# A change to a kernel

A Trainium2 kernel in raw Bass. Each change is traced through the code before it is run; then its result is given, and at the end why.

## The inputs

From the reference program:

~~~python
kernel_name = 'mk_flamingo_gated_d1_seqx_r4_b667d5'
~~~

The reference program's inputs, by name, type and shape:

~~~text
x: float32 [4, 512, 256]
ctx_1024: float32 [4, 1601, 256]
itok_BxS_0_511: int32 [4, 512]
g_xattn: float32 [1]
g_ffn: float32 [1]
L0_xattn_Wq: float32 [256, 256]
L0_xattn_Wkv: float32 [512, 256]
L0_xattn_Wo: float32 [256, 256]
L0_ffn_gate_w: float32 [8, 256]
L0_ffn_w1: float32 [8, 256, 1024]
L0_ffn_b1: float32 [8, 1024]
L0_ffn_w2: float32 [8, 1024, 256]
L0_ffn_b2: float32 [8, 256]
~~~

## The kernel

This version passes the check below. Parts that the changes do not touch are left out, as marked.

~~~python
from contextlib import ExitStack, nullcontext
import concourse.bass as bass
from concourse import mybir
P = 128
F32 = mybir.dt.float32
F16 = mybir.dt.float16
BF16 = mybir.dt.bfloat16
I32 = mybir.dt.int32
U8 = mybir.dt.uint8
U32 = mybir.dt.uint32
ALU = mybir.AluOpType
ACT = mybir.ActivationFunctionType
AX_X = mybir.AxisListType.X
HEADS, WIN, TOP_K = 16, 4, 2
# ... lines 15 to 18 left out
def flamingo_layer(nc, x, ctx_in, seg, g_xattn, g_ffn, Wq, Wkv, Wo, gate_w, w1, b1, w2, b2, out):
    B, S, D = x.shape
    CTX = ctx_in.shape[1]
    E, _, F = w1.shape
    T = B * S // P
    TPB = S // P
# ... lines 25 to 31 left out
    CTX_ROWS = CTX + WIN - 1
# ... lines 33 to 37 left out
    assert TPB == 4 and KC == 2 and FC == 8 and T == 16 and UNITS == 2 * T and D == 256
# ... lines 39 to 44 left out
    seg_tiles = seg.rearrange("b (t p) -> (b t) p", p=P)
# ... lines 46 to 49 left out
    xd_v = xd.rearrange("(t p) d -> t p d", p=P)
    xd_comb = xd.rearrange("(t p) d -> p t d", p=P)[:, :, D:XD]
    out_rows = out.rearrange("b s d -> (b s) d")
    out_v = out_rows.rearrange("(t p) d -> t p d", p=P)
    with ExitStack() as ctx:
        def sb(name, shape, dt):
            return ctx.enter_context(nc.sbuf_tensor(name, shape, dt))
        def sem(name):
            return ctx.enter_context(nc.semaphore(name))
        w_parts = sb("w_parts", [P, UNITS + 2, 2, UC], F16)
        xs = sb("xs", [P, T, D], F32)
        sel = sb("sel", [P, HOME, WIN, 2 * D], F32)
        WT = sb("WT", [P, 2, KC, D], F32)
# ... lines 63 to 69 stand in the diff
        aT = sb("aT", [P, KC, P], F32)
        x2 = sb("x2", [P, 2, D], F32)
        x2T = sb("x2T", [P, KC, P], F32)
        xsplit = sb("xsplit", [P, 3, 2 * D], F16)
        ident = sb("ident", [P, P], F32)
        ident16 = sb("ident16", [P, P], F16)
        not_ahead = sb("not_ahead", [P, P], F16)
        far_ahead = sb("far_ahead", [P, P], F16)
        ones16 = sb("ones16", [P, P], F16)
        sel0, sel1, sel2, sel3 = (sel[:, i, :, :].rearrange("p j c -> p (j c)") for i in range(HOME))
        iota_i = x2[:, 0, 0:P].bitcast(I32)
        iota = sb("iota", [P, P], F32)
        twice = sb("twice", [P, P, 2], F16)
# ... lines 83 to 93 left out
        tok_i = sb("tok_i", [P, T], I32)
        half = sb("half", [P, T], F32)
        segr_i = x2[0:T, 0, P:2 * P].bitcast(I32)
        segr = xn[0:T, 0, 0:P]
        segt = sb("segt", [P, T], F32)
        mask = sb("mask", [P, T, WIN], F32)
        win_f = sb("win_f", [P, T], F32)
        win_near = sb("win_near", [P, T], I32)
        win_all = sb("win_all", [P, T], I32)
        away_i = sb("away_i", [P, WIN], I32)
        away = sb("away", [P, WIN], F32)
        seg_top = sb("seg_top", [T, 1], F32)
        seg_max = sb("seg_max", [1, 1], F32)
        general_i = sb("general_i", [1, 1], I32)
# ... lines 108 to 116 left out
        prob = sb("prob", [P, 2, WIN, HEADS], F32)
        top = sb("top", [P, HEADS], F32)
        den = sb("den", [P, HEADS], F32)
        rden = sb("rden", [P, HEADS], F32)
        logit = sb("logit", [P, T, E], F32)
        last_places = w_parts[:, UNITS:UNITS + 2, :, :].rearrange("p u a c -> p (u a c)")
        early = w_parts[:, UNITS - 8:UNITS, :, :].rearrange("p u a c -> p (u a c)").bitcast(F32)
        wq_raw = early[:, 0:512].rearrange("p (o c) -> p o c", o=2)
        wo_raw = early[:, 512:1024].rearrange("p (o c) -> p o c", o=2)
        wkv_raw = early[:, 1024:2048].rearrange("p (o c) -> p o c", o=4)
        ctx0 = early[:, 2048:3072].rearrange("p (b d) -> p b d", b=B)
        WkvT = early[:, 3072:4096].rearrange("p (k c) -> p k c", k=KC)
        ctxT = early[:, 4096:5120].rearrange("p (b k c) -> p b k c", b=B, k=KC)
        kv_sb = early[:, 5120:7168].rearrange("p (b c) -> p b c", b=B)
        kv_g = early[:, 7168:7680]
        ctx_g = early[:, 7680:7936]
# ... lines 133 to 139 stand in the diff
        gate_raw = xsplit[0:E, 1, :].bitcast(F32)
        row_hot = sel0.bitcast(F16).rearrange("p (n r i) -> p n r i", r=P, i=2)
        col_tok = sel2.bitcast(F16)[:, 0:2 * T * NT].rearrange("p (n q i) -> p n q i", q=NT, i=2)
        flat_xnT = xnT[:, :, :].rearrange("p k c -> p (k c)")
        late_x2T = sel0[:, 1024:1536].rearrange("p (n k c) -> p n k c", n=2, k=KC)
        late_split = sel1[:, 1024:1792].bitcast(F16).rearrange("p (n c) -> p n c", n=3)
        spare = sel3
        def over(i, *dims, spare=spare):
            names = " ".join("abc"[:len(dims)])
            n = 1
            for d in dims:
                n *= d
            return spare[:, i:i + n].rearrange(f"p ({names}) -> p {names}", **dict(zip("abc", dims)))
# ... lines 153 to 171 left out
        order_i = sb("order_i", [P, E + 1], I32)
# ... lines 173 to 176 left out
        r_slot = sb("r_slot", [P, 2, T], I32)
        r_tile = sb("r_tile", [P, 2, T], I32)
# ... lines 179 to 197 left out
        slot_row = over(1740, NT).bitcast(I32)
        slot_w = over(1780, NT)
        tile_e = over(1860, NT).bitcast(I32)
        tile_p = over(1900, NT).bitcast(I32)
        tiles_i = sb("tiles_i", [P, 1], I32)
# ... lines 203 to 212 left out
        ps = ctx.enter_context(nc.psum_tensor("ps", [P, 8, 512], F32))
# ... lines 214 to 218 left out
        score = [ps[:, 5 + i, 0:WIN * HEADS].rearrange("p (j h) -> p j h", j=WIN) for i in range(2)]
        weight = [ps[:, 5 + i, 64:64 + WIN * HEADS].rearrange("p (j h) -> p j h", j=WIN) for i in range(2)]
        ps_o = ps[:, 7, :]
        ps_members = ps[:, 0, 0:E]
        ps_base = ps[:, 1, 0:P]
        ps_row = ps[:, 2, 256:256 + E]
        ps_pad = ps[:, 2, :]
        ps_span = ps[:, 6, :]
        ps_from = ps[:, 7, 256:512]
        ps_prev = ps[:, 7, 128:256]
        ps_list = ps[:, 7, :]
        ps_tile = ps[:, 3, :]
        kv_bank = [None, ps[:, 4, :], ps[:, 7, :], ps[:, 4, :]]
        kv_halves = [ps[:, 4, 0:D], ps[:, 5, 0:D]]
        ps_x16 = ps[:, 0, :].bitcast(F16)
        ps_h = [ps[:, 1:3, :].rearrange("p a c -> p (a c)"), ps[:, 3:5, :].rearrange("p a c -> p (a c)")]
        ps_y = [ps[:, 5, :], ps[:, 6, :]]
# ... lines 236 to 244 stand in the diff
            rt shifts_ok rt_exp comb_ok rt_ps b2_zeroed row_ps row_ok pad_hot_ok pad_ps pad_ok span_ps span_ok from_ps from_ok prev_ok tables list_ps tile_ps tile_ok prev_ps comb_in
            slot_w_ok gathered0 gathered1 gathered2 gathered3 xT_ps xT_ok h_ps silu_ok hhi_ok hlo_ok y_half y_ps y_low_ok y_ok scattered out_done""".split()
        s = {n: sem(n) for n in names}
        block = ctx.enter_context(nc.Block())
        def wait(eng, name, value):
            if not isinstance(value, int) or value > 0:
                eng.wait_ge(s[name], value)
        def slot(u):
            c = u % SLOTS
            if c < HOME:
                return sel[:, c, :, :]
            spot = 16 + 2 * (c - HOME)
            return w_parts[:, spot:spot + 2, :, :].rearrange("p u a c -> p (u a c)").bitcast(F32)\
                .rearrange("p (j c) -> p j c", j=WIN)
        def keys_of(u):
            return slot(u)[:, :, 0:D] if u else picked.rearrange("p (j c) -> p j c", j=WIN)
        def norm_group(u):
            return 1 if u < 1 else 2 if u < TPB else 3 if u < 2 * TPB else 4
# ... lines 263 to 277 left out
        def inverse(some):
            return r_rs[:, some].rearrange("p (t o) -> p t o", o=1).to_broadcast([P, some.stop - some.start, E])
# ... lines 280 to 285 left out
        def spread_mid(ap, n):
            return ap.rearrange("p (o c) -> p o c", o=1).to_broadcast([P, n, ap.shape[1]])
# ... lines 288 to 295 left out
                             for r in (rank, rank + 1)]
            before_, own = places
            return own * 4 + (j - 2), before_ * 4 + j if j < 2 else own * 4 + (j - 4)
        def flag(eng):
            eng.wait_ge(s["seg_flag"], 1)
            return eng.value_load(general_i[0:1, 0:1], min_val=0, max_val=1)
        def weights_in(eng, t):
            e, k = t // 2, t % 2
            rows = (w1_rows, w2_rows)[k]
            n = (D, F)[k]
            dst = w_parts[:, 2 * t + 2:2 * t + 4, :, :].rearrange("p u a c -> p (u a c)").bitcast(F32)\
                .rearrange("p (k n) -> p k n", k=n // P)
            eng.dma_start(dst, rows[e * n:e * n + n, :].rearrange("(k p) n -> p k n", p=P)).then_inc(s[f"w_in{k}"], 16)
# ... lines 309 to 315 stand in the diff
            def tokens_in(b):
                sp.dma_start(xs[:, TPB * b:TPB * b + TPB, :], x_v[:, TPB * b:TPB * b + TPB, :]).then_inc(s[f"x_in{b}"], 16)
            tokens_in(1)
            sp.dma_start(wo_raw, Wo.rearrange("(o p) c -> p o c", p=P)).then_inc(s["wo_in"], 16)
            tokens_in(2)
            def chunk(n, done, src, dst):
                sp.dma_start(ctx_g, ctx_rows[bass.ds(src, P), :]).then_inc(s["g_ctx"], 16)
                sp.wait_ge(s["g_kv"], n + 1)
                sp.dma_start(kv_all[bass.ds(dst, P), :], kv_g).then_inc(s["g_stored"], 16)
                wait(sp, "g_stored", done * 16 + 16)
                sp.sem_inc(s["unused"], 1)
            general = flag(sp)
            with sp.If(general > 0):
                with sp.Fori(0, B) as b:
                    with sp.Fori(0, CHUNKS) as c:
                        chunk(b * (CHUNKS + 1) + c, b * (CHUNKS + WIN) + c, b * CTX + c * P, b * CTX_ROWS + c * P)
                    chunk(b * (CHUNKS + 1) + CHUNKS, b * (CHUNKS + WIN) + CHUNKS, b * CTX + (CTX - P),
                          b * CTX_ROWS + (CTX - P))
                    for i in range(WIN - 1):
                        sp.dma_start(kv_all[bass.ds(b * CTX_ROWS + (CTX + i), 1), :], kv_g[P - 1:P, :])\
                            .then_inc(s["g_stored"], 16)
                    wait(sp, "g_stored", b * (16 * (CHUNKS + WIN)) + 16 * (CHUNKS + WIN))
                    sp.sem_inc(s["unused"], 1)
            def near_out(b):
                sp.wait_ge(s["kv_ok"], b + 2)
# ... lines 341 to 350 stand in the diff
            def step(t):
                now, added = tiles_in(t, 0, -2)
                if now and t % 2 == 0 and t < 14:
                    sp.wait_ge(s["kprod"], t + 1)
                    weights_in(sp, t // 2)
                if t in (1, 3):
                    near_out(2 + t // 2)
                if t == 3:
                    sp.wait_ge(s["b2_hi_ok"], 1)
                    sp.wait_ge(s["b2_lo_ok"], 2)
                    sp.dma_start(b2_split[0], b2_hi[:, :]).then_inc(s["b2_split_out"], 16)
                    sp.dma_start(b2_split[1], b2_lo[:, :]).then_inc(s["b2_split_out"], 16)
                if t == T + 1:
# ... lines 364 to 368 left out
                if t == 13:
                    for b in range(B):
                        sp.wait_ge(s[f"kv_out{b}"], 16)
                    sp.wait_ge(s["wT_ok"], 2)
                    sp.wait_ge(s["sel_in7"], 32)
# ... lines 374 to 383 left out
            sp.wait_ge(s["b2_split_out"], 32)
            sp.dma_start(b2_rows[0:2, :], b2_split.rearrange("i e n -> i (e n)")).then_inc(s["b2_rows_in"], 16)
# ... lines 386 to 394 left out
        def _(pool):
            pool.memset(ident[:, :], 0.0).then_inc(s["consts"], 1)
# ... lines 397 to 403 left out
            pool.affine_select(out=ident[:, :], in_=ident[:, :], compare_op=ALU.not_equal, fill=1.0, base=0,
# ... lines 405 to 415 left out
            def first_norms(n, some):
                pool.wait_ge(s["aggr1"], some.stop)
                pool.tensor_scalar(rstd1[:, some], mv1[:, some, 1], EPS, None, ALU.add).then_inc(s["var1"], 1)
                pool.wait_ge(s["var1"], 2 * n - 1)
                pool.tensor_tensor(rstd1[:, some], rstd1[:, some], half[:, some], ALU.pow).then_inc(s["rstd1_ok"], 1)
                pool.wait_ge(s["rstd1_ok"], n)
                pool.tensor_tensor(shift1[:, some], mv1[:, some, 0], rstd1[:, some], ALU.mult).then_inc(s["var1"], 1)
                pool.wait_ge(s["var1"], 2 * n)
                pool.tensor_scalar(shift1[:, some], shift1[:, some], -1.0, None, ALU.mult).then_inc(s["shift1_ok"], 1)
            pool.iota(away_i[:, :], pattern=[[-1, WIN]], base=0, channel_multiplier=1).then_inc(s["away_ok"], 1)
            pool.wait_ge(s["away_ok"], 1)
            pool.tensor_copy(away[:, :], away_i[:, :]).then_inc(s["away_ok"], 1)
            first_norms(1, slice(0, 1))
            pool.wait_ge(s["b2_hi_ok"], 1)
            pool.tensor_scalar(b2_raw[:, :], b2_raw[:, :], 16.0, None, ALU.mult).then_inc(s["b2_lo_ok"], 1)
            pool.wait_ge(s["b2_lo_ok"], 1)
            pool.tensor_tensor(b2_lo[:, :], b2_raw[:, :], b2_hi[:, :], ALU.subtract).then_inc(s["b2_lo_ok"], 1)
            first_norms(2, slice(1, TPB))
            pool.wait_ge(s["win_ok"], 1)
            general = flag(pool)
            with pool.If(general > 0):
                pool.wait_ge(s["g_stored"], 16 * B * (CHUNKS + WIN))
            def values(u):
                pool.wait_ge(s["prob_ok"], u + 1)
                if u == 0:
                    pool.wait_ge(s["sel_in0"], 16)
                v = slot(u)[:, :, D:2 * D].rearrange("p j (h d) -> p j h d", d=HD)
                pr = prob[:, u % 2, :, :].rearrange("p j (h o) -> p j h o", o=1).to_broadcast([P, WIN, HEADS, HD])
                pool.tensor_tensor(v, v, pr, ALU.mult).then_inc(s["v_ok"], 1)
            def norms(u, n):
# ... lines 446 to 448 left out
                pool.tensor_scalar(var2[:, 0:n], mv2[:, some, 1], EPS, X_SCALE ** -2, ALU.add, ALU.mult)\
# ... lines 450 to 459 left out
            def gather(first, last):
                with pool.If(general < 1):
                    for u in range(first, last):
                        if u >= TPB and u % TPB == 0:
                            pool.wait_ge(s[f"kv_out{u // TPB}"], 16)
                        wait(pool, "aT_ps", u - SLOTS + 1)
                        pool.indirect_dma_start(slot(u).rearrange("p j c -> p (j c)"), None, kv_near[u // TPB],
                                                bass.IndirectOffsetOnAxis(win_near[:, u:u + 1], 0))\
                            .then_inc(s[f"sel_in{u % SLOTS}"], 16)
                with pool.Else():
                    for u in range(first, last):
                        wait(pool, "aT_ps", u - SLOTS + 1)
                        pool.indirect_dma_start(slot(u).rearrange("p j c -> p (j c)"), None, kv_all,
                                                bass.IndirectOffsetOnAxis(win_all[:, u:u + 1], 0))\
                            .then_inc(s[f"sel_in{u % SLOTS}"], 16)
# ... lines 475 to 478 left out
            def shifts(some, found):
                pool.wait_ge(s["rt"], found)
                first = r_m8[:, some, 0:1].to_broadcast([P, some.stop - some.start, E])
                pool.tensor_tensor(r_tmp[:, some, :], logit[:, some, :], first, ALU.subtract).then_inc(s["shifts_ok"], 1)
            with pool.If(general < 1):
                pool.wait_ge(s["pick_ok"], 2)
                pool.sem_inc(s["sel_k"], 1)
                pool.wait_ge(s["kv_out0"], 16)
                for u in (1, 0):
                    pool.indirect_dma_start(slot(u).rearrange("p j c -> p (j c)"), None, kv_near[0],
                                            bass.IndirectOffsetOnAxis(win_near[:, u:u + 1], 0))\
                        .then_inc(s[f"sel_in{u}"], 16)
            with pool.Else():
                pool.indirect_dma_start(slot(0).rearrange("p j c -> p (j c)"), None, kv_all,
                                        bass.IndirectOffsetOnAxis(win_all[:, 0:1], 0)).then_inc(s["sel_in0"], 16)
                pool.wait_ge(s["sel_in0"], 16)
                pool.wait_ge(s["pick_ok"], 2)
# ... lines 496 to 510 stand in the diff
                elif t == 3:
                    gather(6, 8)
                elif 3 < t < T - 4:
                    gather(t + 4, t + 5)
                if 4 <= t < T - 2:
                    remainder(t - 4)
            values(T - 2)
            remainder(T - 6)
            norms(T - 4, 1)
            remainder(T - 5)
            norms(T - 3, 1)
            remainder(T - 4)
            norms(T - 2, 1)
            remainder(T - 3)
# ... lines 525 to 545 left out
            def moe(q, k, live):
# ... lines 547 to 560 left out
                if live(-1):
                    if q == 1:
                        pool.wait_ge(s["out_in"], 16 * T)
                    with filled(pool, tiles[0] if tiles else None, q - 1):
                        wait(pool, "scattered", q * 16 - 16)
                        pool.wait_ge(s["y_ok"], q)
                        pool.indirect_dma_start(out_rows, bass.IndirectOffsetOnAxis(slot_row[:, at(q - 1)], 0),
                                                y_sb[(k + 3) % 4], None, compute_op=ALU.add).then_inc(s["scattered"], 16)
# ... lines 569 to 572 left out
        def _(act):
            act.dma_start(ctx0[:, 0, :], ctx_first[:, 0, :]).then_inc(s["ctx_in0"], 16)
            act.dma_start(xs[:, 0:1, :], x_v[:, 0:1, :]).then_inc(s["x_first"], 16)
            act.dma_start(xs[:, 1:TPB, :], x_v[:, 1:TPB, :]).then_inc(s["x_in0"], 16)
            act.dma_start(b2_raw, b2).then_inc(s["b2_in"], 16)
# ... lines 578 to 582 left out
            act.wait_ge(s["b2_in"], 16)
            act.activation(b2_hi[:, :], b2_raw[:, :], ACT.Copy, scale=16.0).then_inc(s["b2_hi_ok"], 1)
# ... lines 585 to 589 left out
            def first_x(u):
                act.wait_ge(s["shift1_ok"], norm_group(u))
                wait(act, "xnT_ps", u - 1)
                act.activation(xn[:, u % 2, :], xs[:, u, :], ACT.Identity, scale=rstd1[:, u:u + 1],
                               bias=shift1[:, u:u + 1]).then_inc(s["xn_ok"], 1)
            def keys_or_values(h):
                act.wait_ge(s["kv_ps"], h + 1)
                act.activation(kv_sb[:, 0, D * h:D * h + D], kv_halves[h], ACT.Copy).then_inc(s["kv_ok"], 1)
# ... lines 598 to 602 left out
            act.wait_ge(s["kv_ok"], 2)
# ... lines 604 to 613 left out
            def keys_values(b):
                act.wait_ge(s["kv_ps"], b + 2)
                act.activation(kv_sb[:, b, :], kv_bank[b], ACT.Copy).then_inc(s["kv_ok"], 1)
            def first_turned(u):
                act.wait_ge(s["xnT_ps"], u + 1)
                wait(act, "q_ps", u)
                act.activation(xnT[:, :, :].rearrange("p k c -> p (k c)"), ps_t[:, 0:256], ACT.Copy)\
                    .then_inc(s["xnT_ok"], 1)
            def exponentials(t):
                act.wait_ge(s["shifted"], t + 1)
                act.activation(weight[t % 2].rearrange("p j h -> p (j h)"),
                               score[t % 2].rearrange("p j h -> p (j h)"), ACT.Exp,
                               scale=float(HD) ** -0.5).then_inc(s["exped"], 1)
# ... lines 627 to 659 left out
            def picks_kept(h):
                act.wait_ge(s["pick_ps"], h + 1)
                act.activation(picked[:, 512 * h:512 * h + 512], ps[:, 2 + h, :], ACT.Copy).then_inc(s["pick_ok"], 1)
            picks_kept(0)
            act.wait_ge(s["wT_ps"], 1)
            act.activation(WqT.rearrange("p k c -> p (k c)"), ps[:, 6, :], ACT.Copy).then_inc(s["wT_ok"], 1)
            first_turned(0)
            picks_kept(1)
            first_x(1)
            first_turned(1)
            act.wait_ge(s["ctxT_ps"], 2)
            act.activation(ctxT[:, 1:3, :, :].rearrange("p b k c -> p (b k c)"), ps[:, 7, :], ACT.Copy)\
                .then_inc(s["ctxT_ok"], 1)
            act.wait_ge(s["ctxT_ps"], 3)
            act.activation(ctxT[:, 3, :, :].rearrange("p k c -> p (k c)"), ps[:, 4, 0:256], ACT.Copy)\
                .then_inc(s["ctxT_ok"], 1)
            first_x(2)
            exponentials(0)
            keys_values(1)
            act.wait_ge(s["wT_ps"], 2)
            act.activation(WoT.rearrange("p k c -> p (k c)"), ps[:, 7, :], ACT.Copy).then_inc(s["wT_ok"], 1)
# ... lines 681 to 688 stand in the diff
                    .then_inc(s["small_T"], 1)
                act.activation(b1T[:, :], ps[:, 4, 64:64 + E * FC], ACT.Copy).then_inc(s["small_T"], 1)
            for t in range(1, T - 1):
                if t >= 5:
                    token_out(t - 5)
                if t + 3 < T:
                    first_x(t + 3)
                exponentials(t)
                if t >= 4:
                    second_x(t - 4)
                    first_half(t - 4)
                if t >= 1:
                    attended(t - 1)
# ... lines 702 to 789 left out
                    act.activation(e_from[:, :], ps_from[0:E, 0:1], ACT.Copy).then_inc(s["from_ok"], 1)
                    act.wait_ge(s["from_ok"], 1)
                    act.activation(e_prev[:, :], ones16[0:E, :], ACT.Copy, scale=e_from[:, 0:1]).then_inc(s["prev_ok"], 1)
            act.wait_ge(s["rt"], RT_LIST)
            tiles = tile_count(act)
            expert_steps(moe, 2, 0)
        @block.tensor
        def _(pe):
            def spin(n, bank=5):
                for _ in range(n):
                    pe.matmul(ps[:, bank, 0:P], ones16[:, :], ones16[:, :], start=True, stop=True)
            pe.wait_ge(s["consts"], 3)
            spin(28)
            pe.wait_ge(s["consts"], 8)
# ... lines 804 to 810 stand in the diff
                return mm
            pe.wait_ge(s["ctx_in0"], 16)
            context_turn(0, 0, 0).then_inc(s["ctxT_ps"], 1)
            spin(8)
            pe.wait_ge(s["wkv_in"], 16)
            for c in range(KC):
                for o in range(2):
                    mm = pe.transpose(ps[:, 2 + c, o * P:o * P + P], wkv_raw[:, o, c * P:c * P + P], ident[:, :])
            mm.then_inc(s["wkvT_ps"], 1)
            for c in range(KC):
                for o in range(2):
                    mm = pe.transpose(ps[:, 1, c * D + o * P:c * D + o * P + P], wkv_raw[:, 2 + o, c * P:c * P + P],
                                      ident[:, :])
            mm.then_inc(s["wkvT_ps"], 1)
            spin(4)
            def keys_values(b):
                pe.wait_ge(s["ctxT_ok"], 3 if b == 1 else (b + 1) // 2 + 1)
                if b == 3:
                    pe.wait_ge(s["kv_ok"], 3)
# ... lines 830 to 836 left out
                for c in range(KC):
                    mm = pe.matmul(kv_halves[h], ctxT[:, 0, c, :], WkvT[:, c, D * h:D * h + D],
                                   start=(c == 0), stop=(c == KC - 1))
                mm.then_inc(s["kv_ps"], 1)
            general = flag(pe)
            def chunk(n):
                pe.wait_ge(s["g_ctx"], n * 16 + 16)
                for c in range(KC):
                    mm = pe.transpose(ps[:, 6, P * c:P * c + P], ctx_g[:, c * P:c * P + P], ident[:, :])
                mm.then_inc(s["g_ctxT_ps"], 1)
                pe.wait_ge(s["g_ctxT"], n + 1)
                for c in range(KC):
                    mm = pe.matmul(ps[:, 5, :], ctxT_g[:, c, :], WkvT[:, c, :], start=(c == 0), stop=(c == KC - 1))
# ... lines 850 to 855 stand in the diff
            def weight_turn(raw, bank):
                for o in range(2):
                    for c in range(KC):
                        mm = pe.transpose(ps[:, bank, c * D + o * P:c * D + o * P + P], raw[:, o, c * P:c * P + P], ident[:, :])
                mm.then_inc(s["wT_ps"], 1)
            def picks(h):
                pe.wait_ge(s["kv_ok"], 1)
                pe.wait_ge(s["hot_ok"], 2 * h + 2)
                for j in (2 * h, 2 * h + 1):
                    mm = pe.matmul(ps[:, 2 + h, j % 2 * D:j % 2 * D + D], pick_hot[:, j, :], kv_sb[:, 0, 0:D],
                                   start=True, stop=True)
                mm.then_inc(s["pick_ps"], 1)
            def query(u):
                if u == 0:
                    pe.wait_ge(s["wT_ok"], 1)
                pe.wait_ge(s["xnT_ok"], u + 1)
                wait(pe, "kprod", u - 1)
                if u == 1:
                    pe.wait_ge(s["pick_ok"], 2)
                for c in range(KC):
                    mm = pe.matmul(ps_q[u % 2][:, 0:D], xnT[:, c, :], WqT[:, c, :], start=(c == 0), stop=(c == KC - 1))
                mm.then_inc(s["q_ps"], 1)
            def first_turn(u):
                pe.wait_ge(s["xn_ok"], u + 1)
                wait(pe, "xnT_ok", u)
                for c in range(KC):
                    mm = pe.transpose(ps_t[:, c * P:c * P + P], xn[:, u % 2, c * P:c * P + P], ident[:, :])
                mm.then_inc(s["xnT_ps"], 1)
            def values(u):
                wait(pe, "aT_ok", u)
                for c in range(KC):
                    if u < T - 1:
                        pe.wait_ge(s["v_ok"], u + 1)
                    else:
                        pe.wait_ge(s["v_ok_dve"], c + 1)
                    for j in range(WIN):
                        mm = pe.matmul(ps_a[:, c * P:c * P + P], slot(u)[:, j, D + c * P:D + c * P + P],
                                       ident[:, :], start=(j == 0), stop=(j == WIN - 1))
                mm.then_inc(s["aT_ps"], 1)
# ... lines 895 to 900 stand in the diff
            def second_turn(u):
                if u < T - 1:
                    pe.wait_ge(s["x2_ok"], u + 1)
                else:
                    pe.wait_ge(s["x2_last"], 1)
                if u == 0:
                    pe.wait_ge(s["small_T"], 2)
                if u < LATE:
                    wait(pe, "logit_ok", u)
                elif u == LATE:
                    pe.wait_ge(s["xnT_ok"], T)
                elif u == LATE + 1:
                    pe.wait_ge(s["kprod"], T)
                else:
                    pe.wait_ge(s["x2T_ok"], u - 1)
                for c in range(KC):
                    mm = pe.transpose(turned_at(u)[:, c * P:c * P + P], x2[:, u % 2, c * P:c * P + P], ident[:, :])
                mm.then_inc(s["x2T_ps"], 1)
            def logits(u):
                pe.wait_ge(s["x2T_ok"], u + 1)
                if u == LATE:
                    pe.wait_ge(s["kprod"], T - 1)
                elif u > LATE:
                    pe.wait_ge(s["logit_ok"], u - 1)
# ... lines 925 to 931 stand in the diff
            weight_turn(wq_raw, 6)
            first_turn(0)
            picks(1)
            query(0)
            pe.wait_ge(s["ctx_in1"], 16)
            pe.wait_ge(s["segt_ok"], 1)
            context_turn(1, 7, 0)
            context_turn(2, 7, 256).then_inc(s["ctxT_ps"], 1)
            context_turn(3, 4, 0).then_inc(s["ctxT_ps"], 1)
            first_turn(1)
            query(1)
            keys_values(1)
            pe.wait_ge(s["wo_in"], 16)
            weight_turn(wo_raw, 7)
            first_turn(2)
# ... lines 947 to 952 stand in the diff
                pe.wait_ge(s["kv_ok"], 5)
                for c in range(KC):
                    pe.transpose(ps[:, 4, c * E:c * E + E], gate_raw[:, c * P:c * P + P], ident[0:E, 0:E])
                pe.transpose(ps[:, 4, 64:64 + E * FC], b1_raw, ident[0:E * FC, 0:E * FC]).then_inc(s["small_ps"], 1)
            for t in range(1, T - 1):
                if t > 1:
                    query(t + 1)
                values(t - 1)
                if t + 2 < T:
                    first_turn(t + 2)
                if t >= 5:
                    logits(t - 5)
                outputs(t - 1)
# ... lines 966 to 982 left out
            spin(6)
            second_turn(T - 2)
            spin(8)
            logits(T - 2)
            spin(14)
            second_turn(T - 1)
            spin(8)
            logits(T - 1)
            spin(36)
# ... lines 992 to 1000 left out
            spin(48)
            pe.wait_ge(s["rt"], RT_FIRST)
            pe.matmul(ps_span[0:E, 0:1], r_first[0:1, :], ident[0:1, 0:1], start=True, stop=True)
            pe.matmul(ps_span[0:E, 1:2], r_first[0:1, :], ident[0:1, 0:1], start=True, stop=False)
            pe.matmul(ps_span[0:E, 1:2], r_tf[0:1, :], ident[0:1, 0:1], start=False, stop=True).then_inc(s["span_ps"], 1)
# ... lines 1006 to 1010 left out
            spin(8)
# ... lines 1012 to 1015 left out
            spin(8)
            pe.wait_ge(s["rt"], RT_ROWS)
            rows_into_list(0, 8)
            spin(4)
# ... lines 1020 to 1028 left out
            spin(2)
            pe.wait_ge(s["rt"], RT_ROWS + 3)
            rows_into_list(24, 2 * T).then_inc(s["list_ps"], 1)
            spin(72)
# ... lines 1033 to 1083 left out
            def moe(q, k, live):
# ... lines 1085 to 1088 left out
                if q == 0:
                    pe.wait_ge(s["rt"], RT_PREV)
                    pe.matmul(ps_from[0:E, 0:1], r_prev[0:1, :], ident[0:1, 0:1], start=True, stop=True)\
# ... lines 1092 to 1096 left out
                if q == 1:
                    pe.wait_ge(s["b2_rows_in"], 16)
# ... lines 1099 to 1119 left out
                else:
                    if q == -1:
                        spin(6)
# ... lines 1123 to 1145 left out
        def _(dve):
            v = nc.vector
            dve.wait_ge(s["consts"], 11)
            v.tensor_copy(ident16[:, :], ident[:, :]).then_inc(s["cast_consts"], 1)
            v.tensor_copy(iota[:, :], iota_i[:, :]).then_inc(s["cast_consts"], 1)
            v.tensor_copy(tok_f[:, :], tok_i[:, :]).then_inc(s["cast_consts"], 1)
            v.tensor_copy(twice[:, :, :], iota_i[:, :].rearrange("p (r o) -> p r o", o=1).to_broadcast([P, P, 2]))\
# ... lines 1153 to 1155 left out
            v.tensor_scalar(steps[:, :], iota[:, 0:T], float(P), None, ALU.mult).then_inc(s["cast_consts"], 1)
            v.tensor_tensor(eye[:, :, :], spread_mid(iota[:, 0:E], E),
                            iota[:, 0:E].rearrange("p (e o) -> p e o", o=1).to_broadcast([P, E, E]), ALU.is_equal)\
# ... lines 1159 to 1161 left out
            v.tensor_scalar(e_row[:, :], ones16[0:E, :], tok_f[0:E, 0:1], -1.0, ALU.mult, ALU.add)\
                .then_inc(s["cast_consts"], 1)
            v.tensor_scalar(row16[:, :], ones16[:, 0:E], tok_f[:, 0:1], -1.0, ALU.mult, ALU.add)\
                .then_inc(s["cast_consts"], 1)
            dve.wait_ge(s["seg_in"], 16)
            v.tensor_copy(segr[:, :], segr_i[:, :]).then_inc(s["seg_f"], 1)
            dve.wait_ge(s["seg_f"], 1)
            v.tensor_reduce(seg_top[:, :], segr[:, :], AX_X, ALU.max).then_inc(s["seg_top_ok"], 1)
# ... lines 1170 to 1172 left out
            for j in range(WIN):
                v.tensor_scalar(mask[:, :, j], segt[:, :], float(j), MASKED, ALU.is_lt, ALU.mult)
            v.tensor_scalar(win_f[:, :], segt[:, :], float(1 - WIN), 0.0, ALU.add, ALU.max).then_inc(s["segt_ok"], 1)
            def first_norm(first, last):
                for t in range(first, last):
                    v.bn_stats(st1[:, t, :], xs[:, t, :]).then_inc(s["stats1"], 1)
                for t in range(first, last):
                    dve.wait_ge(s["stats1"], t + 1)
                    v.bn_aggr(mv1[:, t, :], st1[:, t, :]).then_inc(s["aggr1"], 1)
            dve.wait_ge(s["x_first"], 16)
            first_norm(0, 1)
            dve.wait_ge(s["wkvT_ps"], 1)
            v.tensor_copy(WkvT[:, 1, 0:D], ps[:, 3, 0:D]).then_inc(s["wkvT_ok1"], 1)
            dve.wait_ge(s["segt_ok"], 2)
            v.tensor_scalar(win_near[:, :], win_f[:, :], float(P - WIN), None, ALU.min)
            for b in range(B):
                last = v.tensor_scalar(win_all[:, TPB * b:TPB * b + TPB], win_f[:, TPB * b:TPB * b + TPB],
                                       float(CTX - 1), float(b * CTX_ROWS), ALU.min, ALU.add)
            last.then_inc(s["win_ok"], 1)
            dve.wait_ge(s["seg_top_ps"], 1)
# ... lines 1193 to 1202 stand in the diff
                v.tensor_scalar(pick_hot[:, j, :], near_win, float(P - WIN), away[:, j:j + 1], ALU.min, ALU.is_equal)\
                    .then_inc(s["hot_ok"], 1)
            for b in range(2):
                dve.wait_ge(s[f"x_in{b}"], 16)
                first_norm(max(TPB * b, 1), TPB * b + TPB)
            def step(t):
                now, added = tiles_in(t, 0, -2)
                c, n = t % SLOTS, t % 2
                if now:
                    keys = keys_of(t)
                    dve.wait_ge(s["q_ps"], t + 1)
                    if t == 0:
                        dve.wait_ge(s["sel_k"], 1)
                    else:
                        dve.wait_ge(s[f"sel_in{c}"], 16 * (t // SLOTS + 1))
                    v.tensor_tensor(keys, keys, spread_mid(ps_q[n][:, 0:D], WIN), ALU.mult).then_inc(s["kprod"], 1)
                    dve.wait_ge(s["kprod"], t + 1)
                    if t == 0:
                        dve.wait_ge(s["kv_ok"], 2)
                    v.tensor_reduce(score[n], keys.rearrange("p j (h d) -> p j h d", d=HD), AX_X, ALU.add)\
                        .then_inc(s["scored"], 1)
                    dve.wait_ge(s["scored"], t + 1)
                    m = mask[:, t, :].rearrange("p (j o) -> p j o", o=1).to_broadcast([P, WIN, HEADS])
                    v.tensor_tensor(score[n], score[n], m, ALU.add).then_inc(s["masked"], 1)
# ... lines 1227 to 1230 left out
                    v.tensor_tensor(score[n], score[n], spread_mid(top[:, :], WIN), ALU.subtract)\
                        .then_inc(s["shifted"], 1)
                if t == 0:
                    dve.wait_ge(s["x_in2"], 16)
                    first_norm(2 * TPB, 3 * TPB)
                if added:
                    residual(t - 2)
                if now:
                    dve.wait_ge(s["exped"], t + 1)
                    wait(dve, "v_ok", t - 1)
                    v.tensor_reduce(den[:, :], weight[n].rearrange("p j h -> p h j"), AX_X, ALU.add)\
# ... lines 1242 to 1245 left out
                    v.tensor_tensor(prob[:, n, :, :], weight[n], spread_mid(rden[:, :], WIN), ALU.mult)\
                        .then_inc(s["prob_ok"], 1)
                if t == 0:
                    dve.wait_ge(s["x_in3"], 16)
                    first_norm(3 * TPB, T)
                if added:
                    second_moments(t - 2)
            def residual(u):
                if u == 0:
                    dve.wait_ge(s["gates_t"], 1)
                dve.wait_ge(s["o_ps"], u + 1)
                row = xs[:, u, :]
                v.scalar_tensor_tensor(out=row, in0=ps_o[:, 0:D], scalar=tanh_g[:, 0:1], in1=row,
                                       op0=ALU.mult, op1=ALU.add).then_inc(s["x1_ok"], 1)
# ... lines 1260 to 1268 left out
            for c in range(KC):
                part_v = slot(T - 1)[:, :, D + c * P:D + c * P + P].rearrange("p j (h d) -> p j h d", d=HD)
                pr = prob[:, (T - 1) % 2, :, c * HEADS // 2:c * HEADS // 2 + HEADS // 2]\
                    .rearrange("p j (h o) -> p j h o", o=1).to_broadcast([P, WIN, HEADS // 2, HD])
# ... lines 1273 to 1275 left out
            v.tensor_scalar(gate2[:, :], tanh_g[:, 1:2], W_UNSCALE * W_SCALE, None, ALU.mult)
# ... lines 1277 to 1281 left out
            def by_expert(ap):
                return ap.rearrange("p (t o) -> p t o", o=1).to_broadcast([P, ap.shape[1], E])
# ... lines 1284 to 1292 left out
            def chosen(some):
                n = some.stop - some.start
                found = r_i8[:, some, 0:2].rearrange("p t (a o) -> p a t o", o=1).to_broadcast([P, 2, n, E])
                numbers = experts.rearrange("p (a t e) -> p a t e", a=1, t=1).to_broadcast([P, 2, n, E])
                link(v.tensor_tensor(r_oh[:, :, some, :], found, numbers, ALU.is_equal))
                link(v.tensor_tensor(r_m16[:, some, :], r_oh[:, 0, some, :], r_oh[:, 1, some, :], ALU.add))
# ... lines 1299 to 1314 left out
            link(v.tensor_reduce(r_sum[:, early], r_ex[:, early, :], AX_X, ALU.add))
# ... lines 1316 to 1323 left out
            link(v.tensor_tensor_scan(r_cum[:, :, :].rearrange("p e t -> p (e t)"), r_go[:, :, :].rearrange("p e t -> p (e t)"),
                                      r_members, 0.0, ALU.mult, ALU.add))
            assert done[0] == RT_CUM
            dve.wait_ge(s["rt_exp"], 2)
            link(v.tensor_reduce(r_sum[:, late], r_ex[:, late, :], AX_X, ALU.add))
# ... lines 1329 to 1331 left out
            link(v.tensor_tensor(r_full[:, :, :], ps_members.rearrange("p (e o) -> p e o", o=1).to_broadcast([P, E, T]),
                                 spread_mid(steps[:, :], E), ALU.is_gt))
            link(v.tensor_reduce(r_tf[:, :], r_full[:, :, :], AX_X, ALU.add))
            link(v.scalar_tensor_tensor(out=r_key[:, :], in0=r_tf[:, :], scalar=float(E), in1=iota[:, 0:E],
                                        op0=ALU.mult, op1=ALU.subtract))
            own_key = r_key[:, :].rearrange("p (e o) -> p e o", o=1).to_broadcast([P, E, E])
            link(v.tensor_tensor(r_more[:, :, :], spread_mid(r_key[:, :], E), own_key, ALU.is_gt))
            link(v.tensor_reduce(r_rank[:, :], r_more[:, :, :], AX_X, ALU.add))
            link(v.tensor_tensor(r_more[:, :, :], r_more[:, :, :], spread_mid(r_tf[:, :], E), ALU.mult))
            link(v.tensor_reduce(r_first[:, :], r_more[:, :, :], AX_X, ALU.add))
            assert done[0] == RT_FIRST
            dve.wait_ge(s["rt_ps"], 2)
            link(v.scalar_tensor_tensor(out=r_from[:, :, :], in0=spread_mid(r_first[:, :], T), scalar=float(P),
                                        in1=ps_base.rearrange("p (t e) -> p t e", e=E), op0=ALU.mult, op1=ALU.add))
# ... lines 1346 to 1348 left out
            with nc.allow_low_precision(reason="one whole number below 8192 and zeros"):
                link(v.tensor_reduce(r_slot[:, :, :], r_at[:, :, :, :], AX_X, ALU.add))
# ... lines 1351 to 1354 left out
            link(v.scalar_tensor_tensor(out=r_row[:, :], in0=tile_of, scalar=-float(P), in1=slots,
                                        op0=ALU.mult, op1=ALU.add))
# ... lines 1357 to 1363 left out
            def spread_pairs(ap, n):
                return ap.rearrange("p (n o i) -> p n o i", o=1, i=2).to_broadcast([P, ap.shape[1] // 2, n, 2])
            def over_pairs(n, width):
                return twice[:, 0:width, :].rearrange("p (o r) i -> p o r i", o=1).to_broadcast([P, n, width, 2])
# ... lines 1368 to 1387 left out
            ranks = iota[:, 0:E].rearrange("p (r o) -> p r o", o=1).to_broadcast([P, E, E])
            link(v.tensor_tensor(r_by[:, :, :], spread_mid(r_rank[:, :], E), ranks, ALU.is_equal))
            link(v.tensor_tensor(r_by[:, :, :], r_by[:, :, :], spread_mid(iota[:, 1:E + 1], E), ALU.mult))
            with nc.allow_low_precision(reason="one small whole number and zeros"):
                link(v.tensor_reduce(order_i[:, 1:E + 1], r_by[:, :, :], AX_X, ALU.add))
# ... lines 1393 to 1398 left out
            link(v.tensor_tensor(l_pad[:, :], l_pad[:, :], l_tile[:, 0:NT], ALU.add))
            link(v.scalar_tensor_tensor(out=l_pad[:, :], in0=listed, scalar=0.5, in1=l_pad[:, :],
                                        op0=ALU.is_lt, op1=ALU.mult))
            link(v.scalar_tensor_tensor(out=slot_row[:, :], in0=listed, scalar=-1.0, in1=l_pad[:, :],
                                        op0=ALU.add, op1=ALU.add))
            assert done[0] == RT_SLOT
            link(v.tensor_tensor(r_end[:, :], r_first[:, :], r_tf[:, :], ALU.add))
# ... lines 1406 to 1409 left out
            def experts_above():
                link(v.tensor_scalar(r_key[:, :], r_rank[:, :], -1.0, None, ALU.add))
                above = r_key[:, :].rearrange("p (e o) -> p e o", o=1).to_broadcast([P, E, E])
                link(v.tensor_tensor(r_by[:, :, :], spread_mid(r_rank[:, :], E), above, ALU.is_equal))
                link(v.tensor_tensor(r_by[:, :, :], r_by[:, :, :], spread_mid(iota[:, 1:E + 1], E), ALU.mult))
                link(v.tensor_reduce(r_prev[:, :], r_by[:, :, :], AX_X, ALU.add))
# ... lines 1416 to 1463 left out
            def rows_out(q, k, m):
                with filled(dve, tiles, q - 1):
# ... lines 1466 to 1471 left out
                    v.scalar_tensor_tensor(out=y_sb[(k + 3) % 4], in0=ps_y[m][:, 0:D], scalar=slot_w[:, at(q - 1)],
                                           in1=y_low[m], op0=ALU.mult, op1=ALU.add).then_inc(s["y_ok"], 1)
# ... lines 1474 to 1479 left out
_INS = ["x", "ctx_1024", "itok_BxS_0_511", "g_xattn", "g_ffn", "L0_xattn_Wq", "L0_xattn_Wkv", "L0_xattn_Wo",
# ... lines 1481 to 1497 left out
~~~

## The check

Each version is built for the chip and then run in the instruction-level simulator with its race detector on. The run must end, and the outputs must be finite and agree with the reference within bounds. A version can fail by a data race, a semaphore race, a deadlock, NaN or inf, wrong values, a read of memory that it has not written, or a refusal by the build. The simulator fills memory that was never written with NaN and refuses most reads of bytes that still belong to an earlier tile.

## Change 1, to the kernel above

~~~diff
--- before.py
+++ after.py
@@ -63,7 +63,7 @@
         WqT, WoT = WT[:, 0, :, :], WT[:, 1, :, :]
         gateT = sb("gateT", [P, KC, E], F32)
         b1T = sb("b1T", [P, E * FC], F32)
-        gates = sb("gates", [P, 2], F32)
+        gates = sb("gates", [1, 2], F32)
         tanh_g = sb("tanh_g", [P, 2], F32)
         xn = sb("xn", [P, 2, D], F32)
         xnT = sb("xnT", [P, KC, P], F32)
@@ -133,7 +133,6 @@
         ctxT_g = early[:, 7936:8192].rearrange("p (k c) -> p k c", k=KC)
         picking = w_parts[:, 0:2, :, :].rearrange("p u a c -> p (u a c)").bitcast(F32)
         pick_hot = picking[:, 0:WIN * P].rearrange("p (j t) -> p j t", j=WIN)
-        near_seg = picking[:, 512:512 + P].bitcast(I32)
         near_win = picking[:, 640:640 + P]
         picked = picking[:, 768:768 + WIN * D]
         b1_raw = xsplit[0:E * FC, 0, 0:2 * P].bitcast(F32)
@@ -236,9 +235,9 @@
         names = """unused x_first x_in0 x_in1 x_in2 x_in3 seg_in wkv_in ctx_in0 ctx_in1 wraw_in wo_in small_in w_in0 w_in1 consts cast_consts
             seg_f seg_top_ok seg_top_ps segt_ps segt_ok seg_max_ok seg_flag win_ok
             wkvT_ps wkvT_ok0 wkvT_ok1 ctxT_ps ctxT_ok kv_ps kv_ok kv_out0 kv_out1 kv_out2 kv_out3
-            wT_ps wT_ok small_ps small_T gates_t b2_in b2_hi_ok b2_lo_ok b2_rows_in b2_split_out
+            wT_ps wT_ok small_ps small_T gates_ps gates_t b2_in b2_hi_ok b2_lo_ok b2_rows_in b2_split_out
             g_ctx g_ctxT_ps g_ctxT g_kv_ps g_kv g_stored
-            stats1 aggr1 var1 rstd1_ok shift1_ok xn_ok xnT_ps xnT_ok q_ps near_in away_ok near_f near_w hot_ok pick_ps pick_ok sel_k sel_in0 sel_in1 sel_in2 sel_in3 sel_in4 sel_in5 sel_in6 sel_in7
+            stats1 aggr1 var1 rstd1_ok shift1_ok xn_ok xnT_ps xnT_ok q_ps away_ok near_w hot_ok pick_ps pick_ok sel_k sel_in0 sel_in1 sel_in2 sel_in3 sel_in4 sel_in5 sel_in6 sel_in7
             kprod scored masked topped shifted exped summed inverted prob_ok v_ok v_ok_dve aT_ps aT_ok o_ps
             x1_ok stats2 aggr2 var2_ok rstd2_ok shift2_ok x2_ok x2_last x2hi_ok xsplit_ok xd_out0 xd_out1 xd_out2 x2T_ps x2T_ok logit_ps logit_ok
             w_hi_ok w_lo_ok out_in
@@ -309,7 +308,6 @@
         @block.sync
         def _(sp):
             sp.dma_start(segr_i[:, :], seg_tiles).then_inc(s["seg_in"], 16)
-            sp.dma_start(near_seg, seg_tiles[0:1, :].to_broadcast([P, P])).then_inc(s["near_in"], 16)
             sp.dma_start(wkv_raw, Wkv.rearrange("(o p) c -> p o c", p=P)).then_inc(s["wkv_in"], 16)
             sp.dma_start(wq_raw, Wq.rearrange("(o p) c -> p o c", p=P)).then_inc(s["wraw_in"], 16)
             sp.dma_start(ctx0[:, 1:B, :], ctx_first[:, 1:B, :]).then_inc(s["ctx_in1"], 16)
@@ -341,10 +339,8 @@
                 sp.dma_start(kv_near[b], kv_sb[:, b, :]).then_inc(s[f"kv_out{b}"], 16)
             sp.wait_ge(s["kv_out0"], 16)
             tokens_in(3)
-            sp.dma_start(gates[:, 0:1], g_xattn.rearrange("(o n) -> o n", o=1).to_broadcast([P, 1]))\
-                .then_inc(s["small_in"], 16)
-            sp.dma_start(gates[:, 1:2], g_ffn.rearrange("(o n) -> o n", o=1).to_broadcast([P, 1]))\
-                .then_inc(s["small_in"], 16)
+            sp.dma_start(gates[:, 0:1], g_xattn.rearrange("(o n) -> o n", o=1)).then_inc(s["small_in"], 16)
+            sp.dma_start(gates[:, 1:2], g_ffn.rearrange("(o n) -> o n", o=1)).then_inc(s["small_in"], 16)
             sp.dma_start(b1_raw, b1.rearrange("e (c p) -> (e c) p", p=P)).then_inc(s["small_in"], 16)
             sp.dma_start(gate_raw, gate_w).then_inc(s["small_in"], 16)
             near_out(1)
@@ -496,15 +492,15 @@
                 pool.tensor_scalar(keys_of(0), slot(0)[:, :, 0:D], 1.0, None, ALU.mult).then_inc(s["sel_k"], 1)
                 pool.indirect_dma_start(slot(1).rearrange("p j c -> p (j c)"), None, kv_all,
                                         bass.IndirectOffsetOnAxis(win_all[:, 1:2], 0)).then_inc(s["sel_in1"], 16)
+            gather(2, TPB)
             first_norms(3, slice(TPB, 2 * TPB))
-            gather(2, 3)
             for t in range(T - 1):
                 if t >= 1:
                     values(t - 1)
                 if t >= 4 and t % 2 == 0:
                     norms(t - 4, 2)
                 if t == 1:
-                    gather(3, 5)
+                    gather(4, 5)
                     first_norms(4, slice(2 * TPB, T))
                 elif t == 2:
                     gather(5, 6)
@@ -681,8 +677,8 @@
             first_turned(2)
             first_x(3)
             keys_values(2)
-            act.wait_ge(s["small_in"], 64)
-            act.activation(tanh_g[:, :], gates[:, :], ACT.Tanh).then_inc(s["gates_t"], 1)
+            act.wait_ge(s["gates_ps"], 1)
+            act.activation(tanh_g[:, :], ps[:, 7, 0:2], ACT.Tanh).then_inc(s["gates_t"], 1)
             def small_turned():
                 act.wait_ge(s["small_ps"], 1)
                 act.activation(gateT[:, :, :].rearrange("p k c -> p (k c)"), ps[:, 4, 0:KC * E], ACT.Copy)\
@@ -804,7 +800,9 @@
             pe.wait_ge(s["seg_f"], 1)
             pe.transpose(ps[:, 7, 0:T], segr[:, :], ident[0:T, 0:T]).then_inc(s["segt_ps"], 1)
             pe.wait_ge(s["seg_top_ok"], 1)
-            pe.transpose(ps[0:1, 6, 0:T], seg_top[:, :], ident[0:T, 0:T]).then_inc(s["seg_top_ps"], 1)
+            pe.transpose(ps[0:1, 6, 0:T], seg_top[:, :], ident[0:T, 0:T])
+            pe.matmul(ps[:, 6, P:2 * P], ident[0:1, 0:1].to_broadcast([1, P]), segr[0:1, :], start=True, stop=True)\
+                .then_inc(s["seg_top_ps"], 1)
             def context_turn(b, bank, first):
                 for c in range(KC):
                     mm = pe.transpose(ps[:, bank, first + c * P:first + c * P + P], ctx0[:, b, c * P:c * P + P], ident[:, :])
@@ -850,6 +848,7 @@
                 mm.then_inc(s["g_kv_ps"], 1)
             with pe.If(general > 0):
                 pe.wait_ge(s["kv_ok"], 2)
+                pe.wait_ge(s["near_w"], 1)
                 with pe.Fori(0, B * (CHUNKS + 1)) as n:
                     chunk(n)
                 pe.wait_ge(s["g_kv"], B * (CHUNKS + 1))
@@ -895,6 +894,8 @@
             def outputs(u):
                 pe.wait_ge(s["aT_ok"], u + 1)
                 wait(pe, "x1_ok", u)
+                if u == 0:
+                    pe.wait_ge(s["gates_t"], 1)
                 for c in range(KC):
                     mm = pe.matmul(ps_o[:, 0:D], aT[:, c, :], WoT[:, c, :], start=(c == 0), stop=(c == KC - 1))
                 mm.then_inc(s["o_ps"], 1)
@@ -925,7 +926,7 @@
                 for c in range(KC):
                     mm = pe.matmul(logits_at(u), x2T_at(u)[:, c, :], gateT[:, c, :], start=(c == 0), stop=(c == KC - 1))
                 mm.then_inc(s["logit_ps"], 1)
-            spin(6, 0)
+            spin(12, 0)
             picks(0)
             pe.wait_ge(s["seg_max_ok"], 1)
             pe.wait_ge(s["wraw_in"], 16)
@@ -947,6 +948,10 @@
             pe.wait_ge(s["wT_ok"], 2)
             keys_values(2)
             query(2)
+            pe.wait_ge(s["small_in"], 64)
+            pe.wait_ge(s["kv_ok"], 4)
+            pe.matmul(ps[:, 7, 0:2], ident[0:1, 0:1].to_broadcast([1, P]), gates[0:1, :], start=True, stop=True)\
+                .then_inc(s["gates_ps"], 1)
             pe.wait_ge(s["kv_ok"], 4)
             def small_turn():
                 pe.wait_ge(s["small_in"], 64)
@@ -1193,10 +1198,8 @@
             v.tensor_reduce(seg_max[:, :], ps[0:1, 6, 0:T], AX_X, ALU.max).then_inc(s["seg_max_ok"], 1)
             dve.wait_ge(s["seg_max_ok"], 1)
             v.tensor_scalar(general_i[:, :], seg_max[:, :], float(P), None, ALU.is_ge).then_inc(s["seg_flag"], 1)
-            dve.wait_ge(s["near_in"], 16)
-            v.tensor_copy(near_win, near_seg).then_inc(s["near_f"], 1)
-            dve.wait_ge(s["near_f"], 1)
-            v.tensor_scalar(near_win, near_win, float(1 - WIN), 0.0, ALU.add, ALU.max).then_inc(s["near_w"], 1)
+            dve.wait_ge(s["seg_top_ps"], 1)
+            v.tensor_scalar(near_win, ps[:, 6, P:2 * P], float(1 - WIN), 0.0, ALU.add, ALU.max).then_inc(s["near_w"], 1)
             dve.wait_ge(s["near_w"], 1)
             dve.wait_ge(s["away_ok"], 2)
             for j in range(WIN):
~~~

### Trace

1. Hunks in order.
 - `gates` becomes [1, 2].
 - `near_seg` is dropped from `picking`.
 - Semaphores `near_in` and `near_f` go; `gates_ps` comes.
 - SP loses the broadcast load of `near_seg`; the two gate loads now write one row.
 - Pool issues `gather(2, TPB)` (units 2 and 3) before `first_norms(3, ...)`; at t = 1 only unit 4 remains.
 - Act takes tanh from `ps[:, 7, 0:2]` after `gates_ps`.
 - PE adds a K = 1 matmul into bank 6 columns 128:256, and `seg_top_ps` moves onto it.
 - PE's general branch waits for `near_w`; `outputs(0)` waits for `gates_t`; `spin(6, 0)` becomes `spin(12, 0)`; a K = 1 matmul writes bank 7 columns 0:2.
 - DVE builds `near_win` from bank 6.

2. Gate loads. `gates[:, 0:1]` is now [1, 1], and the source `rearrange("(o n) -> o n", o=1)` of a one-element gate is [1, 1]. Four loads still add 4 x 16 = 64 to `small_in`, and the only printed waits on it ask for 64, the full sum. Reading row 0 only, `gates[0:1, :]`, touches exactly the bytes that were loaded, after `pe.wait_ge(s["small_in"], 64)`. This closes.

3. Operands of the two new matmuls. Stationary: `ident[0:1, 0:1].to_broadcast([1, P])`, one partition, 128 columns of step 0, value 1.0. Moving: `segr[0:1, :]` (128 columns) and `gates[0:1, :]` (2 columns), both fp32 from partition 0. Outputs are [128, 128] and [128, 2] fp32, each in one bank. The product puts the moving row on every partition, exactly what the broadcast loads delivered. The step range in the Trainium skill's TensorE page concerns fast weight load, which excludes fp32, and its range includes 0. The partition comes from dim 0 and the broadcast lies in the free dim, as the SBUF page requires. `ident` is written before: PE has passed `consts` >= 8, and the neighbouring transposes read the same bytes.

4. Values of `near_win`. Previously it held int segment numbers of tile 0, cast to fp32. `segr` row 0 is the same tile-0 row cast by `v.tensor_copy(segr[:, :], segr_i[:, :])`, with PE waiting `seg_f` 1. Multiplying by 1.0 keeps small whole numbers. The add and max then follow as before, and `pick_hot` waits `near_w` 1. One PSUM input to VectorE and an fp32 SBUF output are legal.

5. Does the bank 6 matmul spoil the maximum in `ps[0:1, 6, 0:T]`? With `start=True` only bits of the bank are cleared, not data (the Trainium skill's PSUM page), and columns 128:256 do not meet 0:16. Nothing accumulates there. `seg_top_ps` sits on the later matmul; matmuls complete in program order by the TensorE page, so a count of 1 covers the transpose too. DVE reads both only after that count, hence no bank collision with these writes.

6. Who writes bank 6 next? PE between: banks 0, 5, 2, 3, 1, then key halves in 4 and 5, then bank 0. The non-general path reaches bank 6 with `weight_turn(wq_raw, 6)`, after `picks(0)`, which waits `hot_ok` >= 2. `hot_ok` is incremented by DVE after `dve.wait_ge(s["near_w"], 1)`, so the bank 6 read is finished. `seg_max_ok` covers the other read. In the general path `chunk` transposes into bank 6 earlier; the added `pe.wait_ge(s["near_w"], 1)` covers it. Can that wait hang? PE has already passed `seg_flag`, and after that DVE waits only for `seg_top_ps` before `near_w`, which PE issued before. No cycle.

7. Write after read on `segr`. It lies in `xn[0:T, 0, 0:P]`, and `first_x(0)` on Act overwrites it. `shift1_ok` >= 1 leads back through `aggr1` to DVE before its `seg_top_ps` wait, so that alone does not order the new PE read. Is another order present? Where `first_x(0)` is called, and the five lines before its definition, are left out. PE issues `ctxT_ps`, `wkvT_ps` and `kv_ps` after the new matmul, so any Act wait on one of these ahead of the call covers it. Context and weight copies must come from PSUM before the key matmuls, and the definition of `keys_or_values` stands just after `first_x`, with `kv_ok` 2 awaited soon. DVE prints only `WkvT[:, 1, 0:D]` among those copies. An Act copy of `ctxT` before the call is likely, but not printed. This remains the one residual doubt, with no printed line showing a race.

8. Bank 7 for the gates. `weight_turn(wo_raw, 7)` is copied out by `wT_ok` 2, which PE waits for; `keys_values(2)` writes bank 7. `kv_ok` counts: halves give 1 and 2, b = 1 gives 3, b = 2 gives 4. PE waits `kv_ok` >= 4 before the gate matmul, so Act's read is complete. Act then waits `gates_ps` and reads. The next printed writer is `outputs(0)` into `ps_o`, and it now waits `gates_t` 1. `values(0)` comes before it into `ps_a`, whose bank is left out; `keys_values(3)` uses bank 4. `ps_a` sharing bank 7 would make `values` of a later unit collide with DVE's read of `ps_o` in `residual`, which nothing printed in `values` holds apart. Query and `ps_t` results are already live across the whole-bank writes to bank 7, so they are elsewhere.

9. Deadlock over the gates. Act in `keys_values(2)` needs `kv_ps` 4, issued by PE before `query(2)`. `query(2)` needs `xnT_ok` 3 and `kprod` 1. Act's `first_turned(2)` precedes its wait on `gates_ps`, and `kprod` 1 from DVE needs `q_ps` 1 and `sel_k`, neither behind the gates. SP issues the four small loads after its `seg_flag` wait (in the general path also after its chunk loop) and after `kv_out0`, and before `near_out(1)`, so `small_in` needs nothing that lies behind the gates. `gates_t` follows from `gates_ps` directly on Act, before its loop. PE reaches `outputs(0)` later. The chain ends.

10. Gathers. Units 2 and 3 go to `slot(2)` and `slot(3)`, home places in `sel`; the `aT_ps` values are negative and skipped. `kv_out0` 16 (or `g_stored`) and `win_ok` are already awaited on Pool. `sel_in2` and `sel_in3` get 16 each, matching DVE's `16 * (t // SLOTS + 1)`. The trips are 2-3, then 4 at t = 1, 5 at t = 2, 6-7 at t = 3, 8 at t = 4: each once. Is something early alive in `sel3`? Printed views there (`over`, `slot_row`, `tile_e`) serve the routing at the end; lines 153 to 171 are left out and no printed early writer names that place.

11. Removed names. No printed line still waits on `near_in` or `near_f`, nor reads `near_seg`. `spin(12, 0)` writes bank 0 only, after the key matmuls consumed `ctxT`; it only takes time. SBUF does not grow.

12. Weighing. No certain fault stands. The riskiest access is the new PE read of `segr` before `first_x(0)` rewrites it, closed if Act has waited for any later PE count, which the copies before the key matmuls make likely. Next is bank 7, closed by `kv_ok` 4 and `gates_t`, and bank 6, closed by `hot_ok` and `near_w`. The added waits match precisely the new hazards. The forecast is a pass.

Verdict before the run: it passes the check (chance of passing: 85 in 100).

### Result

The version passed the check.

## Why change 1 passed

A near version failed with a data race:

~~~text
PsumBankConflict: PSUM bank conflict (core 0): PE WRITE(ps) and the earlier Activation READ(ps) both use PSUM bank 0, partitions 0-31, and nothing orders them: the earlier instruction is Activation instruction #29 and engine PE is only synchronized with Activation instructions through #28.
Prior Instruction I-1891 : ACT Activation wait:S[gates_ps]>=1 out=[dt.float32@tanh_g_set:[[2, 128], [1, 2]]] in=[dt.float32@ps_set+256:[[4096, 128], [1, 2]], 0, 1, 0] func=ActivationFunctionType.Tanh  update:S[gates_t]++1
[cut]
~~~

From that version to this one:

~~~diff
--- before.py
+++ after.py
@@ -679,5 +679,5 @@
             keys_values(2)
             act.wait_ge(s["gates_ps"], 1)
-            act.activation(tanh_g[:, :], ps[:, 0, 256:258], ACT.Tanh).then_inc(s["gates_t"], 1)
+            act.activation(tanh_g[:, :], ps[:, 7, 0:2], ACT.Tanh).then_inc(s["gates_t"], 1)
             def small_turned():
                 act.wait_ge(s["small_ps"], 1)
@@ -849,4 +849,5 @@
             with pe.If(general > 0):
                 pe.wait_ge(s["kv_ok"], 2)
+                pe.wait_ge(s["near_w"], 1)
                 with pe.Fori(0, B * (CHUNKS + 1)) as n:
                     chunk(n)
@@ -894,4 +895,6 @@
                 pe.wait_ge(s["aT_ok"], u + 1)
                 wait(pe, "x1_ok", u)
+                if u == 0:
+                    pe.wait_ge(s["gates_t"], 1)
                 for c in range(KC):
                     mm = pe.matmul(ps_o[:, 0:D], aT[:, c, :], WoT[:, c, :], start=(c == 0), stop=(c == KC - 1))
@@ -947,5 +950,6 @@
             query(2)
             pe.wait_ge(s["small_in"], 64)
-            pe.matmul(ps[:, 0, 256:258], ident[0:1, 0:1].to_broadcast([1, P]), gates[0:1, :], start=True, stop=True)\
+            pe.wait_ge(s["kv_ok"], 4)
+            pe.matmul(ps[:, 7, 0:2], ident[0:1, 0:1].to_broadcast([1, P]), gates[0:1, :], start=True, stop=True)\
                 .then_inc(s["gates_ps"], 1)
             pe.wait_ge(s["kv_ok"], 4)
~~~

The new gate values sit in bank 7, which PE and Act already share, so both sides of Act's new read need an order. Before it, `keys_values(2)` fills bank 7 and Act copies it out. `kv_ok` counts two halves, then b = 1 and b = 2, so PE's `pe.wait_ge(s["kv_ok"], 4)` ahead of the gate matmul means that copy has ended. After it, `outputs(0)` writes bank 7 through `ps_o`; its wait for `aT_ok` >= 1, which Act raises in `attended(0)` after the tanh, already orders that write behind the read of `ps[:, 7, 0:2]`, and `pe.wait_ge(s["gates_t"], 1)` states the same order.

The near version put the gates in `ps[:, 0, 256:258]` and had no printed PE wait on `gates_t`. Its message names that Activation read of bank 0, wait `gates_ps`, update `gates_t`, as instruction #29, while PE was synchronized only through #28. The PE write is not named beyond bank 0, partitions 0-31; the wait missing before it was one that covers `gates_t`.

The rule is the message's: a PE write and an Act read of one bank and quadrant must be ordered. The Trainium skill's PSUM page says the same of bank x quadrant, whatever the columns. A run of bank 7 without the `gates_t` wait is not shown.

The trace in hindsight. The forecast was right. Step 8 decided it: `kv_ok` 4 before the gate matmul, and `outputs(0)`, the next PE write to bank 7, ordered after the tanh. Recounted: `kv_ok` reaches 4 as 2 + 1 + 1, and `small_in` reaches 4 x 16 = 64. Some places rested on left-out lines, among them the Act waits before `first_x(0)` in step 7, the banks of `ps_a`, `ps_t` and the query results in step 8 (argued from other uses, not shown), and early users of `slot(3)` in step 10. The pass settles in the simulator that none of these raced; it says nothing about the chip.

To carry over. When a small matmul result is placed in a PSUM bank that other work reuses, check the wait before its write for the previous reader of the bank and the wait before the bank's next PE write for the new reader, whatever the columns.
